# A change to a kernel

A Trainium2 kernel in Tile. Each change is traced through the code before it is run; then its result is given, and at the end why.

## The inputs

From the reference program:

~~~python
kernel_name = 'mk_macaron_d4_jaxref_r8_8adc66'
~~~

The reference program's inputs, by name, type and shape:

~~~text
L0_attn_x: float32 [4, 512, 128]
L0_attn_w_qkv: float32 [384, 128]
L0_attn_w_out: float32 [128, 128]
L0_attn_rel_emb: float32 [129, 8]
L0_ffn_input_patterns: float32 [1024, 128]
L0_ffn_process_input_weights: float32 [512, 1024]
L0_ffn_process_values: float32 [512, 64]
L0_ffn_output_input_weights: float32 [1024, 64]
L0_ffn_output_patterns: float32 [1024, 128]
L1_attn_Wq: float32 [128, 128]
L1_attn_Wk: float32 [128, 128]
L1_attn_Wv: float32 [128, 128]
L1_attn_Wo: float32 [128, 128]
L1_attn_Wb: float32 [128, 16]
L1_attn_bb: float32 [16]
L1_ffn_in_proj_w: float32 [384, 128]
L1_ffn_in_proj_b: float32 [384]
L1_ffn_out_proj_w: float32 [128, 128]
L1_ffn_out_proj_b: float32 [128]
L1_ffn_gate_w: float32 [8, 128]
L1_ffn_gate_b: float32 [8]
L1_ffn_expert_w: float32 [8, 128, 128]
L1_ffn_expert_b: float32 [8, 128]
L1_ffn_ln1_w: float32 [128]
L1_ffn_ln1_b: float32 [128]
L1_ffn_ln2_w: float32 [128]
L1_ffn_ln2_b: float32 [128]
L2_attn_Wqkv: float32 [384, 128]
L2_attn_Wout: float32 [128, 128]
L2_ffn_router_w: float32 [128, 8]
L2_ffn_router_b: float32 [8]
L2_ffn_w1: float32 [8, 128, 1024]
L2_ffn_b1: float32 [8, 1024]
L2_ffn_w2: float32 [8, 512, 128]
L2_ffn_b2: float32 [8, 128]
L3_attn_Wq: float32 [128, 128]
L3_attn_bq: float32 [128]
L3_attn_Wk: float32 [128, 128]
L3_attn_bk: float32 [128]
L3_attn_Wv: float32 [128, 128]
L3_attn_bv: float32 [128]
L3_attn_Wo: float32 [128, 128]
L3_attn_bo: float32 [128]
L3_ffn_wqkv: float32 [2, 128, 1536]
L3_ffn_q_scale: float32 [2, 64]
L3_ffn_k_scale: float32 [2, 64]
L3_ffn_wo: float32 [2, 512, 128]
L3_ffn_ln_g: float32 [2, 128]
L3_ffn_ln_b: float32 [2, 128]
L3_ffn_w1: float32 [2, 128, 682]
L3_ffn_b1: float32 [2, 682]
L3_ffn_w2: float32 [2, 341, 128]
L3_ffn_b2: float32 [2, 128]
~~~

## The kernel

This version passes the check below. Parts that the changes do not touch are left out, as marked.

~~~python
# ... lines 1 to 6 stand in the diff
from concourse import mybir
from concourse._compat import with_exitstack
from concourse.bass import ts
from concourse.masks import make_identity
F32, I32 = mybir.dt.float32, mybir.dt.int32
AF = mybir.ActivationFunctionType
ALU = mybir.AluOpType
AX = mybir.AxisListType
P = 128
B, S, D, H, HD = 4, 512, 128, 16, 8
NT = B * S // P
TB = S // P
NEG = -1.0e30
# ... lines 20 to 22 left out
SC8 = 1.0 / math.sqrt(HD)
HID = int(D * 4 * 2 / 3)
HCH = [(0, 128), (128, 128), (256, HID - 256)]
# ... lines 26 to 32 stand in the diff
        for name, width in blocks:
            self.at[name] = (self.n, self.n + width)
            self.n += width
# ... lines 36 to 38 left out
    def pack(self, parts):
        out = np.zeros((P, self.n), np.float32)
        for name, (a, b) in self.at.items():
            v = np.asarray(parts[name])
            v = v.reshape(v.shape[0], -1)
# ... lines 44 to 50 stand in the diff
W0 = Columns([
    ("ip", 1024), ("piw", 8 * 512), ("pv", 4 * 64), ("oiw", 1024), ("op", 8 * 128),
    ("wqkv", 384), ("wo", 128), ("E", 512),
# ... lines 54 to 65 left out
W2F = Columns([("w1", 1024), ("w2", 4 * 128), ("b1", 8), ("b2", 128)])
W3 = Columns([
# ... lines 68 to 74 left out
VEC = Columns([
# ... lines 76 to 79 left out
WA = max(W0.n, W3.n)
@with_exitstack
def tile_macaron(ctx, tc, x_in, const_in, vec_in, w0_in, ws_in, ws3_in, w2f_in, w3_in, out):
    nc = tc.nc
    pool = lambda name, **kw: tc.tile_pool(name=name, bufs=1, **kw)
    keep = ctx.enter_context(pool("keep"))
    dram = ctx.enter_context(pool("dram", space=bass.MemoryType.DRAM))
    psum = {}
    @contextmanager
    def banks(name, **bufs):
        with pool(name, space=bass.MemoryType.PSUM) as p:
            psum["pool"], psum["bufs"] = p, bufs or {"s": 4, "t": 2, "m": 2}
            yield
    def bank(tag, name):
        n = 2 if tag == "d" else 1
        return psum["pool"].tile([P, n * 512], F32, tag=tag, name=name, bufs=psum["bufs"][tag])
# ... lines 96 to 101 left out
    w0 = keep.tile([P, WA], F32, tag="wa", name="w0")
# ... lines 103 to 111 left out
    vec = keep.tile([P, VEC.n], F32, name="vec")
# ... lines 113 to 125 left out
    CT, ST, causal, kmask, kmax = const("CT"), const("ST"), const("causal"), const("kmask"), const("kmax")
# ... lines 127 to 133 left out
    def mm_in_order(dst, lhsT, rhs, start=True, stop=True):
        tc.keep_in_program_order(nc.tensor.matmul(dst, lhsT=lhsT, rhs=rhs, start=start, stop=stop))
# ... lines 136 to 141 left out
        for _ in range(n):
# ... lines 143 to 145 left out
    def rows(ap, n):
        return ap[:, None, :].to_broadcast([ap.shape[0], n, ap.shape[1]])
    def inverse_root(sb, dst, src, name, op, c, eng=None, steps=False):
        n = src.shape[-1]
        if n <= TB and not steps:
# ... lines 151 to 159 left out
        for to, a, b in ((yy, -0.703952253, 1.681913895), (dst, -0.50000016, 1.50000048)):
            eng.tensor_mul(t, yy, yy)
            if eng is nc.vector:
                eng.scalar_tensor_tensor(t, t, a, xx, ALU.mult, ALU.mult)
                eng.scalar_tensor_tensor(to, t, b, yy, ALU.add, ALU.mult)
            else:
                eng.tensor_mul(t, t, xx)
# ... lines 167 to 173 stand in the diff
        r = keep.tile([P, TB], F32, tag="ln_r", name="ln_r", bufs=3)
        for t in range(TB):
            first = nc.vector.bn_stats(st[:, t, :], src[:, b * TB + t, :])
            if pinned and t == 0:
                tc.keep_in_program_order(first)
            nc.vector.bn_aggr(mv[:, t, :], st[:, t, :])
        if gathering(b):
            inverse_root(keep, r, mv[:, :, 1], "ir4s", ALU.add, 1e-5, None, True)
        else:
            inverse_root(keep, r, mv[:, :, 1], "ir4", ALU.add, 1e-5, eng)
        return mv, r
    def scaled(dst, src, b, stats, pinned=False):
        mv, r = stats
        for t in range(b * TB, b * TB + TB):
            i = t - b * TB
# ... lines 189 to 195 stand in the diff
    def scaled_by_act(dst, src, b, stats):
        mv, r = stats
        m = keep.tile([P, TB], F32, tag="ln_m", name="ln_m", bufs=3)
# ... lines 199 to 206 left out
    def normalize(dst, src, b, pinned=False):
        scaled(dst, src, b, statistics(src, b, None, pinned))
# ... lines 209 to 213 left out
    clock, chains = [0], []
    def chain(b):
        parts = deque()
        chains.append([b, clock[0], parts])
        return lambda gap, f, products=True: parts.append((gap, f, products))
    def run(c):
        c[1] = clock[0]
        c[2].popleft()[1]()
        if not c[2]:
            chains.remove(c)
    def tick(busy=False):
        clock[0] += 1
        for c in list(chains):
# ... lines 227 to 233 stand in the diff
            scaled(y, x, b, st[0], pinned)
# ... lines 235 to 247 stand in the diff
            for c in reversed(list(chains)):
                if b in (None, c[0]):
                    run(c)
    def take(b):
        finish_chains(b)
        if b in ready:
            ready.discard(b)
            return True
        return False
    def begin_sequence(b, pinned=False):
        if not take(b):
            normalize(y, x, b, pinned)
            turn(b)
    def softmax8(sb, lg):
        r = sb.tile([P, lg.shape[1]], F32, tag="s8", name="s8")
        nc.vector.tensor_reduce(r, lg, AX.X, ALU.max)
        nc.vector.tensor_sub(lg, lg, bcast(r, 8))
# ... lines 265 to 278 left out
    def l0_ffn(tag, chained):
        with pool(tag) as sb:
# ... lines 281 to 290 left out
            for b in range(B):
                begin_sequence(b, True)
                for c in range(8):
                    pa = bank("s", "pa")
# ... lines 295 to 321 left out
                two = [sb.tile([64, P], F32, tag=f"two{i}", name="two") for i in range(2)]
# ... lines 323 to 341 left out
                sums = [sb.tile([P, 8, B], F32, tag=f"sums{i}", name="sums") for i in range(2)]
# ... lines 343 to 419 left out
            def update(b):
                xb = x[:, ts(b, TB), :]
                nc.vector.scalar_tensor_tensor(xb, rows(pb[:, ts(b, D)], TB), 0.5, xb, ALU.mult, ALU.add)
# ... lines 423 to 440 left out
    def l0_attn(l0_tiles):
        pin = tc.keep_in_program_order
        with pool("l0a") as sb:
# ... lines 444 to 479 left out
                    pin(nc.vector.tensor_add(qe, pe3, rows(const("m0o"), H)))
# ... lines 481 to 543 left out
            def turn_weights(n):
                s = steps[n].rearrange("p (a h) k -> p a (h k)", h=2)
                PT = sb.tile([P, 8, P], F32, tag="PT", name="PT", bufs=2)
# ... lines 547 to 552 left out
            def with_values(n):
                b, t = n // TB, n % TB
                PT = steps.pop(n)
# ... lines 556 to 600 left out
    VW = HD + 1
# ... lines 602 to 630 left out
    def dense_attention(sb, prepare, finish, wo, masked, tiles=None):
# ... lines 632 to 635 left out
        qxs, PTs, pos, later = {}, {}, {}, {}
# ... lines 637 to 687 left out
        def weights(step, half, pks):
            q0 = step % TB * P if masked else 0
            PT = sb.tile([P, 2, S], F32, tag="PT", name="PT", bufs=4)
# ... lines 691 to 698 left out
        def with_values(step, part):
# ... lines 700 to 712 left out
            PT = [PTs[step, half] for half in range(2)]
# ... lines 714 to 832 left out
        yb, xb = y[:, ts(b, TB), :], x[:, ts(b, TB), :]
        ew, eb = WS(ws, "ew"), WS(ws, "eb")
        st = {}
# ... lines 836 to 901 left out
        spare = chain(b)
# ... lines 903 to 933 left out
    def l1_attn(vms):
        with pool("l1a") as sb, banks("l1aps", d=2, m=3, o=1):
# ... lines 936 to 952 left out
            def scale(b):
# ... lines 954 to 963 left out
                for t in range(TB):
                    a = vm[:, t, 0, 0:1]
                    to = bass.AP(a.tensor, a.offset, [list(a.ap[0]), [32, 4], [D + HD, 4], [1, HD]])
# ... lines 967 to 970 left out
            def to_features(n):
# ... lines 972 to 981 left out
            def scores(n):
                qkT, qm = steps[n]["qkT"], steps[n].pop("qm")
                PT = sb.tile([P, H, P], F32, tag="PT", name="PT", bufs=2)
                for half in range(2):
                    pss = bank("d", "ps_1a")
# ... lines 987 to 992 left out
                    to = PT[:, ts(half, 8), :]
                    if half:
                        nc.scalar.copy(to.rearrange("p h l -> p (h l)"), pss)
                        nc.gpsimd.affine_select(
                            to, to, pattern=[[0, 8], [1, P]], base=0, channel_multiplier=-1, compare_op=ALU.is_ge, fill=0.0
# ... lines 998 to 1001 left out
            def with_values(n):
# ... lines 1003 to 1025 left out
                steps[n] = {"oT": oT}
            def output(n):
                b, t = n // TB, n % TB
                pz = bank("m", "pz_1a")
                mm_in_order(pz[:, :D], steps.pop(n)["oT"], wo)
                xt = x[:, b * TB + t, :]
                nc.vector.tensor_add(xt, pz[:, :D], xt)
                if t == TB - 1:
                    leave_normed(b, chain(b), 3)
                    del seqs[b]
            for n in range(-6, NT + 3):
                for part, lag in ((project, -6), (to_features, -1), (scores, 0), (with_values, 1), (output, 2)):
                    if 0 <= n - lag < NT:
                        part(n - lag)
# ... lines 1040 to 1046 stand in the diff
        pl = bank("m", "pl2")
        for t in range(TB):
            mm_in_order(pl[:, ts(t, 8)], yT[:, b, ts(t, P)], WS(ws, "2f_rw"))
        nc.vector.tensor_add(
            routed["g"][:, ts(b, TB), :], pl[:, : TB * 8].rearrange("p (t e) -> p t e", e=8), rows(VEC(vec, "2f_rb"), TB)
# ... lines 1052 to 1057 stand in the diff
            g = routed["g"][:, tiles, :]
            if k:
                routed.clear()
            softmax8(sb, g)
            oh = st["oh"] = first_max(sb, g, "oh")
            cum = [sb.tile([P, PASS, 8], F32, tag=f"cum{i}", name=f"cum{i}") for i in range(2)]
            src = oh
            for i in range(3):
                n, dst = 1 << i, cum[i % 2]
                nc.vector.tensor_copy(dst[:, :n, :], src[:, :n, :])
                nc.vector.tensor_add(dst[:, n:, :], src[:, n:, :], src[:, : PASS - n, :])
                src = dst
            before = sb.tile([P, PASS, 8], F32, tag="before", name="before")
            nc.vector.tensor_sub(before, src, oh)
# ... lines 1072 to 1077 stand in the diff
            mm_in_order(pos[:, 0:n], const("m1"), flat(oh), False, True)
            ni = sb.tile([P, 8], I32, tag="ni", name="ni")
            nf, base, end = (sb.tile([P, 8], F32, tag=v, name=v) for v in ("nf", "base", "end"))
# ... lines 1081 to 1084 left out
            nc.vector.tensor_mul(tri, rows(nf, 8), const("lower8").rearrange("p (e i) -> p e i", i=8))
            nc.vector.tensor_reduce(base, tri, AX.X, ALU.add)
            nc.vector.tensor_add(end, base, nf)
            past = sb.tile([P, SLOTS, 8], F32, tag="past", name="past")
            nc.vector.tensor_tensor(past, bcast(const("iota")[:, :SLOTS], 8), rows(end, SLOTS), ALU.is_ge)
            es = sb.tile([P, SLOTS], F32, tag="es", name="es")
            nc.vector.tensor_reduce(es, past, AX.X, ALU.add)
            ei = st["ei"] = sb.tile([P, SLOTS], I32, tag=f"ei{k}", name="ei")
            nc.vector.tensor_scalar_min(ei, es, 7.0)
            to = sb.tile([P, PASS, 8], F32, tag="to", name="to")
# ... lines 1095 to 1098 left out
            at = st["at"] = keep.tile([P, PASS], I32, tag=f"at{k}", name="at")
            di, qi = (sb.tile([P, PASS], I32, tag=v, name=v) for v in ("di", "qi"))
            df, slot, place = (sb.tile([P, PASS], F32, tag=v, name=v) for v in ("df", "slot", "place"))
            nc.vector.tensor_reduce(df, to, AX.X, ALU.add)
# ... lines 1103 to 1106 left out
            nc.vector.tensor_copy(place, di)
            st["in_place"] = sb.tile([P, PASS, P], F32, tag="in_place", name="in_place")
            in_slot = st["in_slot"] = sb.tile([P, PASS, SLOTS], F32, tag="in_slot", name="in_slot")
            nc.vector.tensor_tensor(in_slot, rows(const("iota")[:, :SLOTS], PASS), bcast(slot, SLOTS), ALU.is_equal)
            nc.vector.tensor_mul(in_slot, in_slot, bcast(const("row1")[:, tiles], SLOTS))
            for t in range(PASS):
                nc.vector.tensor_scalar(st["in_place"][:, t, :], const("iota"), place[:, t : t + 1], None, ALU.is_equal)
        def find():
            pi = bank("m", "pi")
            for t in range(PASS):
# ... lines 1117 to 1142 stand in the diff
            w1, b1 = W2F(w[s], "w1"), W2F(w[s], "b1")
# ... lines 1144 to 1152 stand in the diff
        def result(s):
            po = bank(tags["m"], "po2")
# ... lines 1155 to 1172 stand in the diff
            y[:, i, :], None, st["od"][:, :], bass.IndirectOffsetOnAxis(ap=st["at"][:, j : j + 1], axis=0)
        )
    def returned(b, at, gap):
        def update():
            xb, yb = x[:, ts(b, TB), :], y[:, ts(b, TB), :]
# ... lines 1178 to 1225 stand in the diff
            v4s.append(sb.tile([P, 16, 4, 4 * VW], F32, name=f"v4{i}"))
            nc.gpsimd.memset(v4s[i], 0.0)
# ... lines 1228 to 1236 stand in the diff
                a = yT[:, b, 0:1]
                pin(nc.scalar.copy(four[b], bass.AP(a.tensor, a.offset, [list(a.ap[0]), [32, 16], [0, 4], [1, 32]])))
            def first(b, n):
# ... lines 1240 to 1242 left out
                pin(nc.vector.tensor_mul(qk[b, n], p1, CT))
            def second(b, n):
                p2 = bank("m", "p2")
                mm_in_order(p2, WS(ws, f"2a_{n}s"), yT[:, b, :])
                t2 = sb.tile([P, S], F32, tag="t2", name="t2", bufs=2)
                pin(nc.vector.tensor_mul(t2, p2, ST))
                nc.gpsimd.tensor_add(qk[b, n], qk[b, n], t2)
            def keys(b, js):
                if b not in kms:
                    kms[b] = sb.tile([P, 4, S], F32, tag="km", name="km", bufs=2)
                for j in js:
                    to, mj = kms[b][:, j, :], kmask[:, j : j + 1]
                    if j % 2:
                        pin(nc.scalar.activation(to, qk[b, "k"], AF.Identity, scale=mj))
                    else:
                        pin(nc.vector.tensor_scalar_mul(to, qk[b, "k"], mj))
            def values(b, n4):
# ... lines 1260 to 1262 left out
                to = v4s[b % 2][:, ts(n4, 4), :, :].rearrange("p n g c -> p (n g) c")
                src = pv.rearrange("p (n r d) -> p n r d", r=4, d=HD)
                if n4 % 2:
                    for r in range(4):
                        at = slice(32 * r, 32 * r + 32)
                        pin(nc.scalar.copy(to[at, :, VW * r : VW * r + HD], src[at, :, r, :]))
                else:
                    a = const("pm4")
                    mask = bass.AP(a.tensor, a.offset, [list(a.ap[0]), [0, 16], [HD, 4], [1, HD]])
                    pin(nc.vector.tensor_mul(to.rearrange("p n (r c) -> p n r c", c=VW)[:, :, :, :HD], src, mask))
            def scores(n):
# ... lines 1274 to 1294 stand in the diff
                pin(nc.vector.tensor_reduce(mx, s3, AX.X, ALU.max))
                nc.gpsimd.tensor_sub(s3, s3, bcast(mx, 32))
                steps[n], steps[n + 1] = s, s
            def exponentials(n):
                if n % 2 == 0:
                    pin(nc.scalar.activation(steps[n], steps[n], AF.Exp, scale=SC8))
            def turn_weights(n):
                s = steps[n][:, n % 2, :, :].rearrange("p h k -> p (h k)")
# ... lines 1303 to 1305 left out
                PT = sb.tile([P, 4, P], F32, tag="PT", name="PT", bufs=2)
                pin(nc.scalar.copy(PT.rearrange("p a b -> p (a b)"), pt))
                steps[n] = PT
            def with_values(n):
                b, t = n // TB, n % TB
                PT = steps.pop(n)
# ... lines 1312 to 1329 left out
            def output(b):
# ... lines 1331 to 1333 left out
                xb = x[:, ts(b, TB), :].rearrange("p t d -> p (t d)")
                pin(nc.vector.tensor_add(xb, po, xb))
                leave_normed(b, chain(b), 4)
            parts = [
                (begin_sequence, -7, 3), (repeated, -4, 4),
                (lambda b: first(b, "k"), -6, 4), (lambda b: second(b, "k"), -5, 3),
                (lambda b: first(b, "q"), -5, 4), (lambda b: second(b, "q"), -4, 3),
                (lambda b: keys(b, (0, 1)), -4, 4), (lambda b: keys(b, (2, 3)), -3, 3),
                (lambda b: values(b, 0), -3, 4), (lambda b: values(b, 1), -2, 3), (lambda b: values(b, 2), -1, 3),
# ... lines 1343 to 1359 stand in the diff
                def prepare(b, vh, seq):
                    def first(n):
                        p1 = bank("m", "p1")
                        mm_in_order(p1, WS3(ws3, f"3a_{n}"), yT[:, b, :])
                        seq[n] = sb.tile([P, S], F32, tag=f"t{n}", name="t1", bufs=2)
                        nc.vector.scalar_tensor_tensor(seq[n], p1, WS3(ws3, f"3a_b{n}"), CT, ALU.add, ALU.mult)
                    def second(n):
                        p2 = bank("m", "p2")
                        mm_in_order(p2, WS3(ws3, f"3a_{n}s"), yT[:, b, :])
                        t2 = sb.tile([P, S], F32, tag="t2", name="t2", bufs=2)
                        nc.vector.scalar_tensor_tensor(t2, p2, WS3(ws3, f"3a_b{n}s"), ST, ALU.add, ALU.mult)
                        nc.gpsimd.tensor_add(seq[n], seq[n], t2)
                    def mark():
                        seq["k"] = marked_keys(sb, seq["k"], kmax)
                        xb = x[:, ts(b, TB), :]
                        nc.gpsimd.tensor_add(xb, xb, rows(VEC(vec, "3a_bo"), TB))
# ... lines 1376 to 1380 left out
                def finish(b, pr):
                    xb = x[:, ts(b, TB), :]
# ... lines 1383 to 1388 left out
    def l3_ffn(w3, tag, first, rb):
        with pool(tag) as sb, banks(tag + "ps", d=3, m=2):
# ... lines 1391 to 1394 left out
            def W(l, name):
                return W3(w3, f"{name}{l}")
# ... lines 1397 to 1417 left out
            def open_unit(u):
# ... lines 1419 to 1421 left out
                hT = sb.tile([P, S], F32, tag="hT", name="hT", bufs=2)
# ... lines 1423 to 1439 left out
                t2 = sb.tile([P, 16, 64], F32, tag="t2", name="t2")
# ... lines 1441 to 1507 left out
            def turn_weights(step):
# ... lines 1509 to 1512 left out
                PT = sb.tile([P, 8, P], F32, tag="PT", name="PT", bufs=2)
                act_copy(PT.rearrange("p h n -> p (h n)"), pt)
                s_state[step]["PT"] = PT
            def with_values(step):
                u, t = step // TB, step % TB
                st = s_state[step]
                PT = st["PT"]
# ... lines 1520 to 1575 left out
                nc.vector.scalar_tensor_tensor(h2, h2, W(l, "lg"), pb[:, :n], ALU.mult, ALU.mult)
            def hidden(u, c, at=whole):
                l, b = units[u]
                a, n = HCH[c]
                h2, w1, m = u_state[u]["h2"][:, at], W(l, "w1"), at.stop - at.start
                if c == 0 and at.start == 0:
                    u_state[u]["hh"] = rb.tile([P, 3, S], F32, tag="hh", name="hh")
                pg, pa = two_banks("pag")
# ... lines 1584 to 1590 left out
            def close_unit(u, at=whole):
# ... lines 1592 to 1596 left out
                for c, (_, n) in enumerate(HCH):
                    mm_in_order(pz[:, :m], w2[:n, c, :], hh[:n, c, at], c == 0, c == 2)
                nc.vector.scalar_tensor_tensor(z, pz[:, :m], W(l, "b2"), z, ALU.add, ALU.add)
                if at.stop == S:
                    del u_state[u]
            def leave(b, at=whole):
# ... lines 1603 to 1606 left out
                tiles = slice(b * TB + t0, b * TB + t0 + n)
                xb = x[:, tiles, :].rearrange("p t d -> p (t d)")
                nc.vector.scalar_tensor_tensor(xb, pt[:, : n * P], 0.5, xb, ALU.mult, ALU.add)
                if first:
# ... lines 1611 to 1628 stand in the diff
                (close_unit, 13, 4), (lambda u: leave(units[u][1]) if units[u][0] else None, 14, 0),
            ]
            later, last = {}, len(units) - 1
            for u in range(len(units)):
                for f, after, place in parts[: -1 if u == last - 1 else None] if u < last else ():
# ... lines 1634 to 1639 stand in the diff
                )):
                    for f, u in later.pop((n, place), ()):
                        f(u)
                    if 0 <= n - lag < n_steps:
                        part(n - lag)
                    tick()
            assert not later, later
            rest = [attended, mean, variance, spread, normed]
            rest += [lambda u, at, c=c: hidden(u, c, at) for c in range(3)] + [close_unit, lambda u, at: leave(units[u][1], at)]
            if first:
                spare = chain(units[last][1])
                for f in rest:
                    spare(1, lambda f=f: f(last, whole), f is not spread)
                    if f is variance:
                        spare(1, lambda: leave(units[last - 1][1]))
            else:
                for f in rest:
                    for at in (slice(0, S // 2), slice(S // 2, S)):
                        f(last, at)
                    if f is attended:
                        leave(units[last - 1][1])
    with pool("ws") as wp:
        ws = wp.tile([P, WS.n], F32, name="ws")
        nc.sync.dma_start(ws, ws_in)
        with banks("ps0"), pool("l0x") as sb:
            tiles = attention0_tiles(sb)
# ... lines 1666 to 1699 stand in the diff
        l3_ffn(w3, "l3g", False, rb)
def _constants():
    f = np.float32
# ... lines 1703 to 1707 left out
    k32, k128 = np.arange(32)[None, :], np.arange(128)[None, :]
    i32, i64 = (p % 32)[:, None], (p % 64)[:, None]
    m0o = (p[:, None] < 32) & (k32 < 31 - i32)
    f8 = np.arange(128) // HD
    m3 = np.where(k128 < 64, k128 >= i64, k128 - 64 <= i64)
    m3f = m3 & ((p[:, None] >= 64) | (k128 >= 64))
    selb = np.zeros((4, 32, B, P), f)
    selb[:, np.arange(B), np.arange(B), :] = 1.0
    perm = np.zeros((P, P), f)
    perm[p, p ^ 1] = 1.0
    return CONST.pack({
# ... lines 1719 to 1725 stand in the diff
        "pm2": (p[:, None] // 64 == f8[None, :] % 2).astype(f),
        "pm4": (p[:, None] // 32 == f8[None, :] % 4).astype(f),
# ... lines 1728 to 1730 left out
        "iota": np.broadcast_to(np.arange(128), (P, 128)), "row1": p[:, None] * PASS + np.arange(NT)[None, :] % PASS + 1,
        "lower8": np.broadcast_to(np.tri(8, 8, -1)[None], (P, 8, 8)),
    })
def _rotary_tables():
    f = np.float32
    half = np.arange(0, 64, 2, dtype=f)
    inv = (f(1.0) / np.power(f(10000.0), half / f(64))).astype(f)
# ... lines 1738 to 1740 left out
    base = ((half + f(0.4 * 64)) / f(1.4 * 64)).astype(f).astype(np.float64)
# ... lines 1742 to 1750 left out
def _layouts(d):
# ... lines 1752 to 1786 left out
    tab = _rotary_tables()
    w3, scales = {}, []
# ... lines 1789 to 1804 left out
    vec = np.concatenate([
        ipb[256:384], d["L1_ffn_out_proj_b"], d["L1_ffn_ln1_w"], d["L1_ffn_ln1_b"], d["L1_ffn_ln2_w"],
        d["L1_ffn_ln2_b"], d["L1_ffn_gate_b"], d["L1_attn_bb"], d["L2_ffn_router_b"], d["L3_attn_bv"], d["L3_attn_bo"],
        *scales,
    ])
# ... lines 1810 to 1815 left out
def kernel(**inputs):
# ... lines 1817 to 1820 left out
    args = [
        nc.dram_tensor(n, a.shape, mybir.dt.from_np(a.dtype), kind="ExternalInput").ap() for n, a in arrays.items()
    ]
    args.append(nc.dram_tensor("out_0_dram", (P, NT, D), F32, kind="ExternalOutput").ap())
# ... lines 1825 to 1829 left out
~~~

## The check

Each version is built for the chip and then run in the instruction-level simulator with its race detector on. The run must end, and the outputs must be finite and agree with the reference within bounds. A version can fail by a data race, a semaphore race, a deadlock, NaN or inf, wrong values, a read of memory that it has not written, or a refusal by the build. The simulator fills memory that was never written with NaN and refuses most reads of bytes that still belong to an earlier tile. Tile gives a tile its slot at its first write; tiles of one tag take their slots in the order in which the code first writes them, while other ready work may be reordered; a deadlock over slots is found when the kernel is built.

## Change 1, to the kernel above

~~~diff
--- before.py
+++ after.py
@@ -1,6 +1,6 @@
 import math
 from collections import deque
-from contextlib import contextmanager
+from contextlib import ExitStack, contextmanager
 import numpy as np
 import concourse.bass as bass
 import concourse.tile as tile
@@ -26,7 +26,10 @@
 KI, KP, KO = 128, 64, 128
 PASS = NT // 2
 SLOTS = PASS + 7
-WITH_ATTN = {(NT, 4), (NT + 1, 1), (NT + 1, 2), (NT + 1, 4), (NT + 2, 1), (NT + 2, 2), (NT + 2, 4), (NT + 3, 2)}
+F_PLACES = {23: 2, 19: 1, 10: 1, 9: 1, 8: 1, 6: 1, 3: 1, 2: 2, 1: 2}
+G_PLACES = {5: 1, 3: 1, 2: 1, 1: 1}
+STARTS = [0, TB, 14, 14 + TB]
+FROM_G = 16
 class Columns:
     def __init__(self, blocks):
         self.at, self.n = {}, 0
@@ -44,7 +47,7 @@
             out[: v.shape[0], a : a + v.shape[1]] = v
         return out
 CONST = Columns([
-    ("CT", S), ("ST", S), ("causal", S), ("m0o", 32), ("m2", 32), ("m3", 128), ("m3f", 128),
+    ("CT", S), ("ST", S), ("causal", S), ("m0o", 32), ("m2", 128), ("m3", 128), ("m3f", 128),
     ("m1", 128), ("bd8", 128), ("pm2", 128), ("pm4", 128), ("perm", 128), ("kmask", 4), ("kmax", 4),
     ("rev", 8), ("selb", 4 * 128), ("iota", 128), ("row1", NT), ("lower8", 64),
 ])
@@ -167,7 +170,7 @@
                 eng.tensor_scalar(t, t, a, b, ALU.mult, ALU.add)
                 eng.tensor_mul(to, t, yy)
     def gathering(b):
-        return bool(passes) and b == B - 1
+        return b == B - 1 and 0 in routed.get("passes", ())
     def statistics(src, b, eng=None, pinned=False):
         st = keep.tile([P, TB, 6], F32, tag="ln_st", name="ln_st", bufs=2)
         mv = keep.tile([P, TB, 2], F32, tag="ln_mv", name="ln_mv", bufs=3)
@@ -189,7 +192,7 @@
             s = nc.vector.tensor_scalar(dst[:, t, :], src[:, t, :], mv[:, i, 0:1], r[:, i : i + 1], ALU.subtract, ALU.mult)
             if pinned:
                 tc.keep_in_program_order(s)
-    ordered, passes = {"act": False}, {}
+    ordered, routed = {"act": False}, {}
     def by_order(i):
         if ordered["act"]:
             tc.keep_in_program_order(i)
@@ -227,7 +230,7 @@
             while c[2] and clock[0] >= c[1] + c[2][0][0] and not (busy and c[2][0][2]):
                 busy |= c[2][0][2]
                 run(c)
-    def leave_normed(b, spare, gap, pinned=False, start=1):
+    def leave_normed(b, spare, gap, pinned=False, start=1, to_route=True):
         st = []
         spare(start, lambda: st.append(statistics(x, b)), False)
         def scale():
@@ -235,13 +238,13 @@
             ready.add(b)
         spare(1, scale, False)
         spare(gap, lambda: turn(b))
-        if routed:
+        if routed and to_route:
             spare(1, lambda: logits(b))
             if b % 2:
                 first, second, third = route(b // 2)
                 spare(1, first, False)
-                spare(routed["gap"], second)
-                spare(routed["gap"], third)
+                spare(routed["gaps"][0], second)
+                spare(routed["gaps"][1], third)
     ready = set()
     def finish_chains(b=None):
         while any(b in (None, c[0]) for c in chains):
@@ -1040,7 +1043,6 @@
                     if part == project or n >= -1 and part != output:
                         tick()
     yds = [dram.tile([P * PASS, D], F32, name=f"yd{i}") for i in range(2)]
-    routed = {}
     def logits(b):
         yd = yds[b // 2].rearrange("(p t) d -> p t d", t=PASS)
         nc.sync.dma_start(yd[:, ts(b % 2, TB), :], y[:, ts(b, TB), :])
@@ -1052,6 +1054,7 @@
         )
     def route(k):
         sb, tiles = routed["sb"], slice(k * PASS, k * PASS + PASS)
+        passes, found = routed["passes"], routed["found"]
         st = {}
         flat = lambda v: v.rearrange("p t e -> p (t e)")
         def choose():
@@ -1072,6 +1075,7 @@
             st["src"], st["before"] = src, before
         def count():
             oh, n = st["oh"], PASS * 8
+            passes[k] = st
             pos = bank("m", "pos")
             mm_in_order(pos[:, n : n + 8], ones, st["src"][:, PASS - 1, :])
             mm_in_order(pos[:, 0:n], ones, flat(st["before"]), True, False)
@@ -1117,26 +1121,34 @@
                 mm_in_order(pi[:, :SLOTS], st["in_place"][:, t, :], st["in_slot"][:, t, :], t == 0, t == PASS - 1)
             come = st["come"] = sb.tile([P, SLOTS], I32, tag=f"come{k}", name="come")
             nc.vector.tensor_scalar(come, pi[:, :SLOTS], -1.0, 0.0, ALU.add, ALU.max)
-            passes[k] = st
+            if k == 0:
+                found()
         return choose, count, find
-    def slot_steps(sb, k, tags, lead=5, **bufs):
-        bufs = {"w": 5, "xg": 4, "xT": 3, "hT": 3, "sg": 4, "o": 4} | bufs
-        st, yd = passes[k], yds[k]
-        ei, come = st["ei"], st["come"]
-        od = st["od"] = dram.tile([P * SLOTS, D], F32, tag=f"od{k}", name="od")
+    def slot_stream(pools, tags, passes):
+        bufs = {"w": 5, "xg": 5, "xT": 2, "hT": 3, "sg": 4, "o": 4}
         w, xT, hT, out_rows = {}, {}, {}, {}
+        def tile(s, name, shape):
+            p = pools[s // SLOTS]
+            return p[name if name in p else "sb"].tile(shape, F32, tag=name, name=name, bufs=(bufs | p)[name + "s"])
+        bufs = {name + "s": n for name, n in bufs.items()}
         def load(s):
-            e = nc.values_load(ei[0:1, s : s + 1], engines=[mybir.EngineType.SP], min_val=0, max_val=7)
-            w[s] = sb.tile([P, W2F.n], F32, tag="w", name="w", bufs=bufs["w"])
+            k, i = divmod(s, SLOTS)
+            e = nc.values_load(passes[k]["ei"][0:1, i : i + 1], engines=[mybir.EngineType.SP], min_val=0, max_val=7)
+            if "wide" in pools[k]:
+                at = s % 5 * W2F.n
+                w[s] = pools[k]["wide"][:, at : at + W2F.n]
+            else:
+                w[s] = tile(s, "w", [P, W2F.n])
             nc.sync.dma_start(w[s], w2f_in[bass.ds(e, 1), :, :].rearrange("e p n -> (e p) n"))
         def fetch(s):
-            xg = sb.tile([P, D], F32, tag="xg", name="xg", bufs=bufs["xg"])
-            nc.gpsimd.indirect_dma_start(xg, None, yd[:, :], bass.IndirectOffsetOnAxis(ap=come[:, s : s + 1], axis=0))
-            xT[s] = xg
+            k, i = divmod(s, SLOTS)
+            xT[s] = tile(s, "xg", [P, D])
+            come = passes[k]["come"]
+            nc.gpsimd.indirect_dma_start(xT[s], None, yds[k][:, :], bass.IndirectOffsetOnAxis(ap=come[:, i : i + 1], axis=0))
         def to_features(s):
             pt = bank(tags["t"], "pt_x")
             transpose_in_order(pt[:, :P], xT[s])
-            xT[s] = sb.tile([P, P], F32, tag="xT", name="xT", bufs=bufs["xT"])
+            xT[s] = tile(s, "xT", [P, P])
             nc.scalar.copy(xT[s], pt[:, :P])
         def hidden(s):
             pg, pa = bank(tags["g"], "pg2"), bank(tags["a"], "pa2")
@@ -1144,9 +1156,9 @@
             for half, p in ((1, pg), (0, pa)):
                 for c in range(4):
                     mm_in_order(p[:, ts(c, P)], w1[:, ts(4 * half + c, P)], xT[s])
-            hT[s] = sb.tile([P, 4, P], F32, tag="hT", name="hT", bufs=bufs["hT"])
+            hT[s] = tile(s, "hT", [P, 4, P])
             for c in range(4):
-                sg = sb.tile([P, P], F32, tag="sg", name="sg", bufs=bufs["sg"])
+                sg = tile(s, "sg", [P, P])
                 nc.scalar.activation(sg, pg[:, ts(c, P)], AF.Sigmoid, bias=b1[:, 4 + c : 5 + c])
                 nc.vector.scalar_tensor_tensor(hT[s][:, c, :], pa[:, ts(c, P)], b1[:, c : c + 1], sg, ALU.add, ALU.mult)
             del xT[s]
@@ -1155,18 +1167,36 @@
             w2 = W2F(w[s], "w2")
             for c in range(4):
                 mm_in_order(po[:, :D], hT[s][:, c, :], w2[:, ts(c, D)], c == 0, c == 3)
-            o = sb.tile([P, D], F32, tag="o", name="o", bufs=bufs["o"])
+            o = tile(s, "o", [P, D])
             nc.vector.tensor_add(o, po[:, :D], W2F(w[s], "b2"))
             out_rows[s] = o
             del w[s], hT[s]
         def send(s):
-            nc.sync.dma_start(od[ts(s, P), :], out_rows.pop(s))
+            k, i = divmod(s, SLOTS)
+            if i == 0:
+                passes[k]["od"] = dram.tile([P * SLOTS, D], F32, tag=f"od{k}", name="od")
+            nc.sync.dma_start(passes[k]["od"][ts(i, P), :], out_rows.pop(s))
+        waiting = []
+        def issue():
+            while waiting:
+                part, i = waiting[0]
+                if ("ei" if part is load else "come") not in passes.get(i // SLOTS, ()):
+                    break
+                part(i)
+                waiting.pop(0)
         def step(n):
-            for part, lag in ((send, 2), (load, -lead), (fetch, -4), (to_features, -1), (hidden, 0), (result, 1)):
-                if 0 <= n - lag < SLOTS:
-                    part(n - lag)
-        return deque(lambda n=n: step(n) for n in range(-max(lead, 4), SLOTS + 2))
-    def fetch_result(i):
+            issue()
+            for part, lag in ((send, 2), (to_features, -1), (hidden, 0), (result, 1), (load, -4), (fetch, -4)):
+                i = n - lag
+                if not 0 <= i < 2 * SLOTS:
+                    continue
+                if part in (load, fetch):
+                    waiting.append((part, i))
+                else:
+                    part(i)
+            issue()
+        return deque((n, lambda n=n: step(n)) for n in range(-4, 2 * SLOTS + 2))
+    def fetch_result(passes, i):
         st = passes[i // PASS]
         j = i % PASS
         nc.gpsimd.indirect_dma_start(
@@ -1178,48 +1208,19 @@
             tc.keep_in_program_order(nc.vector.scalar_tensor_tensor(xb, yb, 0.5, xb, ALU.mult, ALU.add))
         spare = chain(b)
         spare(at, update, False)
-        leave_normed(b, spare, gap, True)
-    def l2_ffn(tag, early, between, ticks, gap, begun=None):
-        ready.clear()
-        own = {"g": "g", "a": "a", "t": "t", "m": "m"}
-        with pool(tag) as sb:
-            with banks(tag + "pa", **early):
-                steps = None
-                if begun:
-                    begun["tags"].update(own)
-                    steps = begun["steps"]
-                tags = {"g": "e", "a": "e", "t": "m", "m": "m"} if "e" in early else own
-                while chains:
-                    n = 0
-                    for c in reversed(list(chains)):
-                        run(c)
-                        if c[0] == B - 1:
-                            n = between.get(len(c[2]), 0)
-                    if steps is None and 0 in passes:
-                        steps = slot_steps(sb, 0, tags)
-                        for _ in range(4):
-                            steps.popleft()()
-                    while n and steps:
-                        steps.popleft()()
-                        n -= 1
-                while steps:
-                    steps.popleft()()
-            with banks(tag + "ps", a=2, g=2, t=2, m=2):
-                steps = slot_steps(sb, 1, own)
-                for i in range(len(steps)):
-                    steps.popleft()()
-                    if 4 <= i < 4 + PASS:
-                        fetch_result(i - 4)
-                        if (i - 4) % TB == TB - 1:
-                            returned((i - 4) // TB, 1, 3)
-                    tick()
-                finish_chains()
-            for b in range(2, B):
-                for i in range(b * TB, b * TB + TB):
-                    fetch_result(i)
-            for b in range(2, B):
-                returned(b, ticks[b - 2], gap)
-        passes.clear()
+        leave_normed(b, spare, gap, True, to_route=False)
+    def run_to(steps, n):
+        while steps and steps[0][0] <= n:
+            steps.popleft()[1]()
+    def with_chains(steps, between):
+        while chains:
+            n = 0
+            for c in reversed(list(chains)):
+                run(c)
+                if c[0] == B - 1:
+                    n = between.get(len(c[2]), 0)
+            for _ in range(n):
+                steps.popleft()[1]()
     def attention2_tiles(sb):
         v4s = []
         for i in range(2):
@@ -1228,9 +1229,9 @@
             for r in range(4):
                 nc.gpsimd.memset(v4s[i][32 * r : 32 * r + 32, :, :, VW * r + HD : VW * r + VW], 1.0)
         return v4s
-    def l2_attn(v4s, slots):
+    def l2_attn(sb, v4s, start, beside):
         pin = tc.keep_in_program_order
-        with pool("l2a") as sb:
+        if True:
             four, qk, kms, steps, ao, aoT = {}, {}, {}, {}, {}, {}
             def repeated(b):
                 four[b] = sb.tile([P, 16, 4, 32], F32, tag="four", name="four")
@@ -1274,21 +1275,22 @@
                 if n % 2:
                     return
                 b = n // TB
-                pss = [bank("s", "ps_2a") for _ in range(4)]
+                pss = [bank("s", "ps_2a") for _ in range(2)]
                 for t2 in range(2):
                     for c in range(4):
                         for g in range(4):
-                            k = 32 * ((n % TB + t2) * 4 + c)
+                            k, at = 32 * ((n % TB + t2) * 4 + c), g % 2 * 2 + t2
                             mm_in_order(
-                                pss[g][32 * c : 32 * c + 32, ts(t2, P)].rearrange("p (j k) -> p j k", k=32),
+                                pss[g // 2][32 * c : 32 * c + 32, ts(at, P)].rearrange("p (j k) -> p j k", k=32),
                                 qk[b, "q"][32 * g : 32 * g + 32, k : k + 32], kms[b][32 * g : 32 * g + 32, :, k : k + 32],
                             )
                 s = sb.tile([P, 2, H, 32], F32, tag="s", name="s", bufs=3)
                 a = const("m2")
-                mask = bass.AP(a.tensor, a.offset, [list(a.ap[0]), [0, 2], [0, 4], [1, 32]])
-                for g in range(4):
+                mask = bass.AP(a.tensor, a.offset, [list(a.ap[0]), [0, 2], [0, 2], [1, P]])
+                for i in range(2):
                     pin(nc.vector.tensor_add(
-                        s[:, :, ts(g, 4), :], pss[g][:, :256].rearrange("p (t j k) -> p t j k", t=2, k=32), mask
+                        s[:, :, ts(i, 8), :].rearrange("p t (g j) k -> p t g (j k)", g=2),
+                        pss[i].rearrange("p (g t n) -> p t g n", g=2, t=2), mask,
                     ))
                 mx = sb.tile([P, 2 * H], F32, tag="mx", name="mx", bufs=2)
                 s3 = s.rearrange("p t h k -> p (t h) k")
@@ -1343,17 +1345,17 @@
                 (lambda b: values(b, 3), 0, 3), (turn_sums, 7, 3), (output, 7, 4),
             ]
             stages = ((scores, 0), (exponentials, 1), (turn_weights, 2), (None, 0), (with_values, 3))
-            for n in range(-9, NT + 4):
+            tiles = {start[b] + t: b * TB + t for b in range(B) for t in range(TB)}
+            for n in range(start[0] - 9, start[-1] + TB + 4):
                 for place, (part, lag) in enumerate(stages):
-                    if part and 0 <= n - lag < NT:
-                        part(n - lag)
+                    if part and n - lag in tiles:
+                        part(tiles[n - lag])
                     for f, at, when in parts:
-                        b, rest = divmod(n - at, TB)
-                        if place == when and not rest and 0 <= b < B:
-                            f(b)
-                    if n >= 0 or place == 0:
+                        if place == when and n - at in start:
+                            f(start.index(n - at))
+                    if n >= start[0] or place == 0:
                         tick()
-                    slots(n, place)
+                    beside(n, place)
     def l3_attn():
         with pool("l3a") as sb:
             with banks("l3apa", **MIX):
@@ -1611,18 +1613,19 @@
                     leave_normed(b, chain(b), 3)
                 else:
                     nc.sync.dma_start(out[:, tiles, :], x[:, tiles, :])
+            def scale_layer(l):
+                tab = W(l, "tab").rearrange("p (t n) -> p t n", t=TB)
+                nc.vector.tensor_mul(tab, tab, rows(VEC(vec, f"3f_s{l}"), TB))
+                pn = bank("m", "pn")
+                w1, a = W(l, "w1"), W3.at[f"lg{l}"][0]
+                for half, name in ((0, "b1a"), (1, "b1g")):
+                    for c, (at, n) in enumerate(HCH):
+                        i = 2 * (3 * half + c)
+                        mm_in_order(pn[:n, i : i + 2], w1[:, half * HID + at : half * HID + at + n], w3[:, a : a + 2])
+                        to = W(l, name)[:n, c : c + 1]
+                        nc.vector.tensor_add(to, to, pn[:n, i + 1 : i + 2])
             if first:
-                for l in range(2):
-                    tab = W(l, "tab").rearrange("p (t n) -> p t n", t=TB)
-                    nc.vector.tensor_mul(tab, tab, rows(VEC(vec, f"3f_s{l}"), TB))
-                    pn = bank("m", "pn")
-                    w1, a = W(l, "w1"), W3.at[f"lg{l}"][0]
-                    for half, name in ((0, "b1a"), (1, "b1g")):
-                        for c, (at, n) in enumerate(HCH):
-                            i = 2 * (3 * half + c)
-                            mm_in_order(pn[:n, i : i + 2], w1[:, half * HID + at : half * HID + at + n], w3[:, a : a + 2])
-                            to = W(l, name)[:n, c : c + 1]
-                            nc.vector.tensor_add(to, to, pn[:n, i + 1 : i + 2])
+                scale_layer(0)
             parts = [
                 (attended, 10, 2), (mean, 10, 4), (variance, 11, 0), (spread, 11, 4), (normed, 12, 0),
                 (lambda u: hidden(u, 0), 12, 5), (lambda u: hidden(u, 1), 13, 0), (lambda u: hidden(u, 2), 13, 0),
@@ -1634,6 +1637,8 @@
                     later.setdefault((u * TB + after, place), []).append((f, u))
                 later.setdefault((u * TB - 2, 0), []).append((norm_unit, u))
                 later.setdefault((u * TB - 1, 0), []).append((open_unit, u))
+            if first:
+                later.setdefault((8, 1), []).append((scale_layer, 1))
             for n in range(-2, n_steps + 6):
                 for place, (part, lag) in enumerate((
                     (project, 0), (to_features, 2), (exponentials, 4), (weights, 3), (turn_weights, 5), (with_values, 6)
@@ -1666,34 +1671,78 @@
             l0_ffn("l0f", True)
             l0_attn(tiles)
             l0_ffn("l0g", False)
-        w3 = keep.tile([P, WA], F32, tag="wa", name="w3")
-        nc.sync.dma_start(w3[:, : W3.n], w3_in)
+        wf = keep.tile([P, WA], F32, tag="wa", name="wf")
         with pool("l2x") as l2x:
-            with pool("l1x") as xb:
+            def stream(sb, gaps, tags, first, second):
+                passes = {}
+                steps = slot_stream((first, second), tags, passes)
+                routed.update({
+                    "g": sb.tile([P, NT, 8], F32, tag="g2f", name="g2f"), "sb": sb, "gaps": gaps, "passes": passes,
+                    "found": lambda: run_to(steps, -2),
+                })
+                return steps, passes
+            late, second = ExitStack(), {}
+            with ExitStack() as first_layer:
+                xb = first_layer.enter_context(pool("l1x"))
                 tiles, vms = attention_tiles(xb), linear_tiles(xb)
                 v4s = attention2_tiles(l2x)
                 for n in "wb":
                     nc.gpsimd.tensor_scalar_mul(VEC(vec, f"ln2{n}"), VEC(vec, f"ln2{n}"), 0.5)
                 l1_ffn("l1f", xb, tiles)
                 l1_attn(vms)
-                routed |= {"g": l2x.tile([P, NT, 8], F32, tag="g2f", name="g2f"), "sb": l2x, "gap": 5}
+                tags = {"g": "e", "a": "e", "t": "m", "m": "m"}
+                rows_of = {"wide": wf, "xg": l2x, "xT": l2x}
+                slots, passes = stream(l2x, (3, 4), tags, rows_of, rows_of)
                 l1_ffn("l1g", xb, tiles)
-                l2_ffn("l2f", {"e": 6, "m": 2}, {23: 3, 19: 2, 10: 4, 2: 3, 1: 3}, (5, 8), 4)
-            with pool("l2s") as l2s:
-                begun = {"tags": {"g": "s", "a": "s", "t": "t", "m": "m"}, "steps": None}
-                def slots(n, place):
-                    if 0 not in passes:
-                        return
-                    if begun["steps"] is None:
-                        begun["steps"] = slot_steps(l2s, 0, begun["tags"], 3, w=3, xT=2, hT=2, sg=2, o=2)
-                        for _ in range(3):
-                            begun["steps"].popleft()()
-                    if (n, place) in WITH_ATTN:
-                        begun["steps"].popleft()()
-                with banks("ps2"):
-                    routed |= {"g": l2x.tile([P, NT, 8], F32, tag="g2f", name="g2f"), "sb": l2x, "gap": 4}
-                    l2_attn(v4s, slots)
-                l2_ffn("l2g", {"a": 2, "g": 2, "t": 2, "m": 2}, {5: 2, 3: 1, 2: 3, 1: 3}, (19, 31), 10, begun)
+                l2s = late.enter_context(pool("l2s", side="right"))
+                rows_of["sb"] = l2s
+                with banks("l2fps", e=6, m=2):
+                    with_chains(slots, F_PLACES)
+                    run_to(slots, SLOTS + 3)
+            with pool("l2a") as sb, banks("ps2"):
+                tags.update({"g": "s", "a": "s", "t": "t", "m": "m"})
+                results = list(range(NT))
+                g = {}
+                def result(n):
+                    for i in results[:n]:
+                        results.pop(0)
+                        fetch_result(passes, i)
+                        if i % TB == TB - 1:
+                            returned(i // TB, 1, 3)
+                def beside(n, place):
+                    if place == 0:
+                        run_to(slots, SLOTS + 13 + n)
+                        if n < -5 or 5 <= n < 9:
+                            result(2)
+                    if (n, place) == (7, 0):
+                        g["steps"], g["passes"] = stream(l2x, (4, 4), tags, rows_of, second)
+                    if n >= FROM_G and place == 2:
+                        run_to(g["steps"], n - FROM_G - 1)
+                l2_attn(sb, v4s, STARTS, beside)
+            slots, passes = g["steps"], g["passes"]
+            with pool("l2g") as sb, banks("l2gps", a=2, g=2, t=2, m=2):
+                tags.update({t: t for t in "gatm"})
+                second["sb"] = sb
+                with_chains(slots, G_PLACES)
+                run_to(slots, SLOTS + 4)
+                w3 = keep.tile([P, WA], F32, tag="wa", name="w3")
+                part = -(-W3.n // 24)
+                results = list(range(NT))
+                while slots:
+                    n = slots[0][0]
+                    run_to(slots, n)
+                    at = (n - SLOTS - 5) * part
+                    nc.sync.dma_start(w3[:, at : at + part], w3_in[:, at : at + part])
+                    if results[0] < PASS:
+                        result(1)
+                    tick()
+                nc.sync.dma_start(w3[:, 12 * part : W3.n], w3_in[:, 12 * part : W3.n])
+                finish_chains()
+            for i in range(PASS, NT):
+                fetch_result(passes, i)
+            for b in range(2, B):
+                returned(b, (19, 31)[b - 2], 10)
+            late.close()
     with pool("l3r") as rb:
         l3_ffn(w3, "l3f", True, rb)
         l3_attn()
@@ -1719,7 +1768,7 @@
         "CT": np.cos(ang), "ST": np.sin(ang) * np.where(p % 2 == 0, -1.0, 1.0)[:, None],
         "causal": np.where(k <= i + S - P, 0.0, NEG),
         "m0o": np.where(m0o, NEG, 0.0),
-        "m2": np.where(k32 <= i32, 0.0, NEG),
+        "m2": np.where(k128 % 32 <= i32, 0.0, NEG),
         "m3": np.where(m3, 0.0, FAR), "m3f": np.where(m3f, 0.0, FAR),
         "m1": (i <= np.arange(P)[None, :]).astype(f),
         "bd8": (f8[:, None] == f8[None, :]).astype(f),
~~~

### Trace

1. Hunks in order.
- Imports: `ExitStack`.
- Constants: `WITH_ATTN` replaced by `F_PLACES`, `G_PLACES`, `STARTS = [0, 4, 14, 18]`, `FROM_G = 16`.
- `CONST`: `m2` widens from 32 to 128 columns.
- `gathering`, `ordered/routed`: `passes` moves inside `routed`.
- `leave_normed`: `to_route`, two gaps.
- `route`: `passes[k] = st` moves into `count`; `find` calls `found()` for k = 0.
- `slot_stream`: one stream of 2·SLOTS = 30 slots (NT = 16, PASS = 8, SLOTS = 15); weights in 5 windows of `wf` or tag `w`; `waiting` queue for `load` and `fetch`; tags `xg`, `xT`, `hT`, `sg`, `o`; DRAM `od{k}`.
- `fetch_result`, `returned`, `run_to`, `with_chains` replace `l2_ffn`.
- `l2_attn`: pool passed in; `scores` uses 2 `s` banks instead of 4, new column index `at`, new mask AP.
- `l2_attn` loop: steps mapped through `start`.
- `l3_ffn`: `scale_layer(1)` deferred to `(8, 1)`.
- Main body: `wf` (tag `wa`), pool `l2s` on the right, `w3` loaded in parts.
- `_constants`: `m2` becomes `k128 % 32 <= i32`.

2. `m2`. The table is [128, 128], four repeats of the 32-wide causal mask, and `pack` writes 128 columns. The mask AP `[0, 2], [0, 2], [1, P]` reads 128 columns, matching (j k) = 4 × 32. Shapes agree.

3. Columns in `scores`. `at = g % 2 * 2 + t2`, bank `pss[g // 2]`.
- g = 0: bank 0, columns 0:128 (t2 = 0) and 128:256 (t2 = 1).
- g = 1: bank 0, columns 256:384 and 384:512.
- g = 2 and 3: the same columns in bank 1.

The reader `pss[i].rearrange("p (g t n) -> p t g n", g=2, t=2)` takes column g·256 + t·128 + n, the same map. Heads `ts(i, 8)` split as (g j) give head 8i + 4g' + j, equal to the old 4g + j. All 512 columns × 4 quadrants are written. Each matmul has `start=True, stop=True` and nothing accumulates, so clearing the bits of neighbours changes no data. The arithmetic is unchanged.

4. Row tiles in `scores`. The operands are `qk[b, "q"][32 * g : 32 * g + 32, ...]` and `kms[b][32 * g : 32 * g + 32, ...]`. The Trainium skill, "TensorE: Matmul & The Clock Gate", states that the row tile comes from the start partition of the operands, that the column tile comes from the output's start partition, and that matmuls on distinct row groups run concurrently, a few nanoseconds apart. So g is the row tile and c the column tile.

First trips, t2 = 0, c = 0, with g innermost:
- g = 0: row tile 0 writes `pss[0][0:32, 0:128]`.
- g = 1: row tile 32 writes `pss[0][0:32, 256:384]`.
- g = 2: row tile 64 writes `pss[1][0:32, 0:128]`.
- g = 3: row tile 96 writes `pss[1][0:32, 256:384]`.

Last trip, t2 = 1, c = 3: g = 2 and g = 3 both write `pss[1][96:128]`, columns 128:256 and 384:512.

5. Do two row tiles write one bank × quadrant with nothing between them? In the old code `pss[g]` gave each row tile a tile of its own, hence a bank of its own, and only column tiles shared a bank. Now g = 0 and g = 1 are neighbours on TensorE, in one bank and one quadrant, 128 fp32 columns each. The Trainium skill, "PSUM — Partial Sum Buffer", states that different row tiles may not access one bank at the same time, that software must synchronise them, and that two such writes into one bank × quadrant raise the collision error from 4 fp32 columns per matmul upward. Disjoint columns do not help, since the unit is the bank × quadrant.

What could order them? `mm_in_order` calls `tc.keep_in_program_order`, which fixes issue order only. Matmuls start and end in program order, but they overlap in between. Tile gives two TensorE instructions queue order only. No semaphore wait stands between g = 0 and g = 1. This is a PSUM bank conflict in every call of `scores` with even n, first at n = 0, on every schedule.

6. Does anything fail before it? First stream, loads and fetches at lag −4. `found()` runs steps −4..−2, which queue slots 0..2; `ei` and `come` for pass 0 are set by then, as `found()` follows the `come` write. `F_PLACES` sums to 12, steps −1..10. Step 10 queues slot 14, the last of pass 0; slot 15 is queued at step 11, run by `run_to(slots, SLOTS + 3)` after `while chains` has ended, when `route(1)` has set `passes[1]`. `to_features(15)` comes at step 14, after the fetch. The chain lengths that `F_PLACES` keys on lie in lines left out.

7. Windows of `wf`. `at = s % 5 * W2F.n`, with W2F.n = 1024 + 512 + 8 + 128 = 1672, so 5 windows need 8360 columns. The printed part of `W0` already sums to 1024 + 4096 + 256 + 1024 + 1024 + 384 + 128 + 512 = 8448, so WA ≥ 8448 holds them. At step n, `result(n − 1)` reads window (n − 1) % 5 and `load(n + 4)` writes the same window. The order tuple puts `result` before `load`, and `load` is only queued, then issued by the last `issue()`. The read precedes the overwrite in program order, which Tile tracks on the one tile.

8. Results against sends. `run_to(SLOTS + 3)` = step 18 covers `send(14)` at step 16, so `od0` is complete before `result(2)` at n = −9..−6 fetches tiles 0..7. `run_to(slots, 28 + n)` reaches step 31, `send(29)`, at n = 3; tiles 8..15 are fetched at n = 5..8. Sequence 2 begins at 14 − 7 = 7, after `returned(2)` at n = 6; sequence 3 begins at 11. At n = 7 the second `stream` fills `routed`, and `to_route=False` keeps `returned` chains from routing. `output(0)` at n = 7, place 4, sees `routed` filled.

9. Second stream. `beside` runs to step n − 17, at most 8 for n = 25. `G_PLACES` adds 4, steps 9..12; slot 15 is queued at step 11 and waits in `waiting` until `ei` and `come` exist. It uses `second["sb"]`, set before `with_chains`. `tile` finds `bufs` by closure at call time.

10. `w3`. After step 19, steps 20..31 load parts 0..11, and the last DMA loads from 12·part to `W3.n`; the union is all of `W3.n`. Tag `wa` has one slot; the last reader of `wf` is `result(14)` at step 15, before `w3` is created. `result(1)` runs 8 times while `results[0] < PASS`; `results` and `passes` are rebound in the same function scope, so the closure sees the new ones.

11. `scale_layer(1)` at `(8, 1)` must precede the first use of layer 1's `tab` and biases; the list `units` is left out. The SBUF total cannot be formed, as the pool contents are mostly left out.

12. Weighing. Steps 2, 3 and 6 to 10 close on printed lines. The conflict of step 5 is certain on every schedule, at the first `scores` call of `l2_attn`, and ranks above the open points of step 11. The forecast is a failure by PSUM bank conflict between row tiles 0 and 32 in `pss[0]`.

Verdict before the run: it fails with a data race (chance of passing: 10 in 100).

### Result

The version failed with a data race.

~~~text
PsumBankConflict: PSUM bank conflict (core 0): PE WRITE(ps_2a_13009) and the earlier PE WRITE(ps_2a_13009) both use PSUM bank 4, partitions 0-31, and nothing orders them: the earlier instruction is PE instruction #4599 and engine PE is only synchronized with PE instructions through #4593. PSUM collision: two Tensor Engine matmuls from different row tiles (stationary operands at SBUF partitions 0 and 32, tiling mode 32x32) write the same PSUM bank quadrant (partitions 0-31 and 0-31) without ordering. The PE array runs different row tiles of one tiling mode concurrently; on trn2 this is NRT error 1004 (PSUM_COLLISION) at 4 or more fp32 columns per matmul and silently wrong sums at 1-2 columns.
Prior Instruction I-13011 :  PE Matmult wait:S[Pool_49]>=468 out=[dt.float32@ps_2a_13009_set:[[512, 32], [1, 128]]] in=[dt.float32@km_12840_set:[[2048, 32], [512, 4], [1, 32]], dt.float32@t1_12767_set:[[512, 32], [1, 32]]] start_tensor_calc=True stop_tensor_calc=True tile_size=(32, 32) tile_position=(0, 0) 
Current Instruction I-13012 :  PE Matmult out=[dt.float32@ps_2a_13009_set+256:[[512, 32], [1, 128]]] in=[dt.float32@km_12840_set+65536:[[2048, 32], [512, 4], [1, 32]], dt.float32@t1_12767_set+16384:[[512, 32], [1, 32]]] start_tensor_calc=True stop_tensor_calc=True tile_size=(32, 32) tile_position=(32, 0) 
~~~

## Trying a fix

Step 5 found it. Instruction I-13011 is g = 0 at tile_position (0, 0) and I-13012 is g = 1 at (32, 0), offset 256 of the same `ps_2a_13009`, bank 4, partitions 0-31. Each row tile needs its own bank; tag `s` has four.

~~~diff
--- before.py
+++ after.py
@@ -1276,20 +1276,20 @@
                     return
                 b = n // TB
-                pss = [bank("s", "ps_2a") for _ in range(2)]
+                pss = [bank("s", "ps_2a") for _ in range(4)]
                 for t2 in range(2):
                     for c in range(4):
                         for g in range(4):
-                            k, at = 32 * ((n % TB + t2) * 4 + c), g % 2 * 2 + t2
+                            k = 32 * ((n % TB + t2) * 4 + c)
                             mm_in_order(
-                                pss[g // 2][32 * c : 32 * c + 32, ts(at, P)].rearrange("p (j k) -> p j k", k=32),
+                                pss[g][32 * c : 32 * c + 32, ts(t2, P)].rearrange("p (j k) -> p j k", k=32),
                                 qk[b, "q"][32 * g : 32 * g + 32, k : k + 32], kms[b][32 * g : 32 * g + 32, :, k : k + 32],
                             )
                 s = sb.tile([P, 2, H, 32], F32, tag="s", name="s", bufs=3)
                 a = const("m2")
-                mask = bass.AP(a.tensor, a.offset, [list(a.ap[0]), [0, 2], [0, 2], [1, P]])
-                for i in range(2):
+                mask = bass.AP(a.tensor, a.offset, [list(a.ap[0]), [0, 2], [1, P]])
+                for g in range(4):
                     pin(nc.vector.tensor_add(
-                        s[:, :, ts(i, 8), :].rearrange("p t (g j) k -> p t g (j k)", g=2),
-                        pss[i].rearrange("p (g t n) -> p t g n", g=2, t=2), mask,
+                        s[:, :, ts(g, 4), :].rearrange("p t j k -> p t (j k)"),
+                        pss[g][:, :256].rearrange("p (t n) -> p t n", t=2), mask,
                     ))
                 mx = sb.tile([P, 2 * H], F32, tag="mx", name="mx", bufs=2)
~~~

Row tile g writes only `pss[g]`, and a reused bank waits for its vector read. The four adds still use the 128-column `m2` and cover 16 heads in both steps. Tag `s` stays at four banks, now shared in turn with `hidden`; every wait points backward in program order, so a deadlock looks unlikely. The main risk is a second fault in the slot streams or in layer 3, which the first run may never have reached. Chance of passing: 77 in 100.

The patched version passed the check.

The run confirms that separate banks per row tile remove the conflict, and the whole program passes the simulator's check; the patched version was not run on a chip. The patch cures the fault. It gives up the packing into two banks and the two wider adds, and keeps the wide `m2` and the rest of the change. A wait between row tiles sharing a bank would be another cure. The forecast's "a reused bank waits for its vector read" is too narrow: in `hidden`, `pg` is read by `nc.scalar.activation`.

## Why change 1 failed

The rule that decides the case is in the Trainium skill, "PSUM — Partial Sum Buffer": different row tiles must not write one bank × quadrant at once, whatever the columns, and software has to keep them apart. Before the change `pss[g]` gave each row tile its own bank, so queue order was enough. A chip would be harmed: by that page, 128 fp32 columns per matmul raise the collision error (not run).

The trace in hindsight. Step 5 decided it, on the tile positions from step 4, and both hold against the message.

Step 1 lists `fetch_result` and `returned` among the functions that replace `l2_ffn`, but both stood in the code before and were only altered; `run_to` and `with_chains` are new. Steps 6 and 11 rested on left-out lines: the chain lengths behind `F_PLACES`, the list `units` and the pool contents. Step 12 therefore went too far in saying that step 6 closes on printed lines. The build completed, so SBUF space sufficed. The patch touches `scores` alone, so the patched version ran with `scale_layer(1)` at `(8, 1)`, the `wf` windows and the `w3` parts as the change wrote them, and the check found no fault there. The trace named no second fault, and none showed.

To carry over. When a change packs matmul outputs into fewer PSUM banks, list for each bank × quadrant the start partitions of the operands that write it. Two different row tiles of one tiling mode there need separate banks or quadrants, a wait or an explicit drain between them, since disjoint columns and program order do not keep them apart.
